# A change to a kernel

A Trainium2 kernel in raw Bass. Each change is traced through the code before it is run; then its result is given, and at the end why.

## The inputs

From the reference program:

~~~python
kernel_name = 'mk_gnn_preln_d4_gnn_r8_c6f7a5'
~~~

The reference program's inputs, by name, type and shape:

~~~text
x: float32 [6250, 96]
src: int32 [200000]
dst: int32 [200000]
edge_attr_32: float32 [200000, 32]
L0_gnn_W_in: float32 [96, 96]
L0_gnn_b_in: float32 [96]
L0_gnn_gcn_W: float32 [3, 96, 96]
L0_gnn_gcn_b: float32 [3, 96]
L0_gnn_W_out: float32 [96, 96]
L0_gnn_b_out: float32 [96]
L1_gnn_W1: float32 [96, 96]
L1_gnn_b1: float32 [96]
L1_gnn_a1: float32 [1]
L1_gnn_W2: float32 [96, 96]
L1_gnn_b2: float32 [96]
L2_gnn_mW1: float32 [128, 96]
L2_gnn_mb1: float32 [96]
L2_gnn_mW2: float32 [96, 96]
L2_gnn_mb2: float32 [96]
L2_gnn_gW1: float32 [128, 96]
L2_gnn_gb1: float32 [96]
L2_gnn_gW2: float32 [96, 1]
L2_gnn_gb2: float32 [1]
L2_gnn_uW1: float32 [192, 96]
L2_gnn_ub1: float32 [96]
L2_gnn_uW2: float32 [96, 96]
L2_gnn_ub2: float32 [96]
L2_gnn_ln_g: float32 [96]
L2_gnn_ln_b: float32 [96]
L3_gnn_qW: float32 [96, 96]
L3_gnn_kW: float32 [96, 96]
L3_gnn_vW: float32 [96, 96]
~~~

## The kernel

This version passes the check below. Parts that the changes do not touch are left out, as marked.

~~~python
from contextlib import ExitStack
import numpy as np
import concourse.bass as bass
from concourse import mybir
F32 = mybir.dt.float32
BF16 = mybir.dt.bfloat16
F16 = mybir.dt.float16
I32 = mybir.dt.int32
ALU = mybir.AluOpType
ACT = mybir.ActivationFunctionType
AX_X = mybir.AxisListType.X
N = 6250
EDGES = 200000
D = 96
ED = 32
HEADS = 4
DH = D // HEADS
P = 128
TILES = -(-N // P)
NPAD = TILES * P
FULL = N // P
REST = N - FULL * P
GRP = 4
GROUPS = -(-TILES // GRP)
# ... lines 25 to 63 left out
assert PER // MARK == HOMES
# ... lines 65 to 67 left out
assert SUB * LAGS <= P
DEPTH = 4
assert QG * SETS == GRPS and QG <= P and E % ROW == 0
# ... lines 71 to 73 left out
BOUNDED = ("W_in_T", "gcn_T0", "gcn_T1", "gcn_T2", "W_out_T", "L1_gnn_W1", "L1_gnn_W2")
HEADS_TOP, HEADS_UNIT = 4.0, 64.0
assert D * HEADS_TOP * HEADS_UNIT < 32768.0
HALF = (TILES + 1) // 2
DEEP = 6
assert TILES % DEEP == 1 and DEEP % 2 == 0
GW = 3 * D
BIASES = ["L0_gnn_b_in", "L0_gnn_b_out", "L1_gnn_b1", "L1_gnn_b2", "L2_gnn_mb1", "L2_gnn_gb1", "L2_gnn_mb2",
          "L2_gnn_ub1", "L2_gnn_ub2", "L2_gnn_ln_g", "L2_gnn_ln_b"]
WEIGHTS = ["W_in_T", "gcn_T0", "gcn_T1", "gcn_T2", "W_out_T", "L1_gnn_W1", "L1_gnn_W2", "mW1_x", "gW1_x",
           "L2_gnn_mW2", "uW1_x", "uW1_a", "L2_gnn_uW2", "L3_gnn_qW", "L3_gnn_kW", "L3_gnn_vW"]
C_ID, C_TRI, C_IOTA = 0, P, 2 * P
# ... lines 86 to 89 left out
C_OPEN = C_BOUND + SETS
C_SPARE = C_OPEN + 1
C_W = C_SPARE + 1
ZERO_ROW = E + 1
# ... lines 94 to 99 stand in the diff
LAG = 3
SLOTS = 4
MT = 7
CHUNKS = TILES // MT
RING = 3
assert CHUNKS * MT == TILES
# ... lines 106 to 108 left out
assert MT - GRP <= GRP and (NPAD - (GROUPS - 1) * SB) * GRP <= SB
HIGH, LOW = float(np.exp(np.float32(10.0))), float(np.exp(np.float32(-10.0)))
def shape_constants():
    c = np.zeros((P, C_W), np.float32)
    c[:, C_ID:C_ID + P] = np.eye(P)
# ... lines 114 to 122 left out
def build(nc, x, src, dst, row_heads, src_rows, dst_rows, edge_t, consts, weights, bias, gcn_b, scalars, gate_w, mg_edge, qk_w, out):
# ... lines 124 to 139 left out
    with ExitStack() as ctx:
# ... lines 141 to 146 left out
        X = sb("X", [P, TILES, D])
        H = sb("H", [P, TILES, D])
        T = sb("T", [P, TILES, D])
        VA = sb("VA", [P, TILES * (D + AW)])
        V = VA[:, 0:TILES * D].rearrange("p (t f) -> p t f", t=TILES)
        AGG = VA[:, TILES * D:].rearrange("p (t f) -> p t f", t=TILES)
        KV = VA[:, 0:TILES * 2 * D].rearrange("p (t f) -> p t f", t=TILES)
        GA = sb("GA", [P, 2 * ROOM * (GW + 2 * D)])
        G = GA[:, 0:2 * U * GW].rearrange("p (h u f) -> p h u f", h=2, u=U)
        A = GA[:, 2 * U * GW:2 * U * (GW + 2 * D)].rearrange("p (h u f) -> p h u f", h=2, u=U)
# ... lines 157 to 162 stand in the diff
        di = [sb(f"di{h}", [CH, U], I32) for h in (0, 1)]
        ai = [sb(f"ai{h}", [CH, U], I32) for h in (0, 1)]
        flags = sb("flags", [CH, 4])
        tops = sb("tops", [P, TILES])
# ... lines 167 to 172 left out
        C = sb("C", [P, C_W])
# ... lines 174 to 176 left out
        B = sb("B", [P, len(BIASES) + 3, D])
# ... lines 178 to 187 left out
        st = sb("st", [P, 5, TILES])
# ... lines 189 to 201 left out
        h_flat = H[:, :, :].rearrange("p t f -> p (t f)")
        v_flat = V[:, :, :].rearrange("p t f -> p (t f)")
# ... lines 204 to 216 left out
        spread = ea_flat[:, 0:6 * TILES].rearrange("p (t k) -> p t k", k=6)
# ... lines 218 to 286 left out
        Vt = GA[:, NPAD:2 * NPAD].rearrange("p (t e f) -> p t e f", t=TILES, e=HEADS)
# ... lines 288 to 294 left out
        after = SLOTS * HEADS * SB
        ident_b = VA[:, after:after + P // 2].bitcast(F16)
# ... lines 297 to 347 left out
        scaled_ready = sem("scaled_ready")
# ... lines 349 to 354 left out
        stats_wanted = sem("stats_wanted")
        stats_ready = sem("stats_ready")
# ... lines 357 to 375 left out
        gelu_wanted = sem("gelu_wanted")
# ... lines 377 to 386 left out
        weighted = onehot_ready
# ... lines 388 to 402 left out
        values_cleared = sem("values_cleared")
# ... lines 404 to 406 left out
        nodes_free = sem("nodes_free")
# ... lines 408 to 424 left out
        def first(i):
# ... lines 426 to 430 left out
        def tiles(eng, body, n):
# ... lines 432 to 445 left out
        def passed(eng, s):
            eng.sem_inc(s, 1)
# ... lines 448 to 470 left out
        def tiles_of(b):
            return range(GRP * b, min(GRP * b + GRP, TILES))
# ... lines 473 to 486 left out
        def _(sp):
            def load(to, of):
                sp.dma_start(to, of).then_inc(inputs_landed, 16)
            sp.dma_start(heads_i, row_heads.unsqueeze(0).to_broadcast((QG, E // ROW))).then_inc(consts_landed, 16)
            sp.dma_start(C[:, :], consts).then_inc(consts_landed, 16)
# ... lines 492 to 496 left out
            sp.dma_start(X[:, 0:FULL, :], by_tile(x[0:FULL * P, :])).then_inc(nodes_in, 16)
            sp.dma_start(X[0:REST, FULL, :], x[FULL * P:N, :]).then_inc(nodes_in, 16)
# ... lines 499 to 515 left out
            def put_tables(k, *tables):
                for g in range(GROUPS):
                    sp.wait_ge(table_ready, (k - 1) * GROUPS + g + 1)
                    group = slice(GRP * g, min(GRP * g + GRP, TILES))
                    for to, of in tables:
                        sp.dma_start(by_tile(to)[:, group, :], of[:, group, :]).then_inc(table_stored, 16)
# ... lines 522 to 612 left out
            def masks(m):
# ... lines 614 to 616 left out
                elif m < RING:
                    sp.wait_ge(nodes_free, 2)
# ... lines 619 to 623 left out
            def put_out(k):
                sp.wait_ge(out_ready, k + 1)
                full = slice(GRP * k, min(GRP * k + GRP, FULL))
                if full.stop > full.start:
                    sp.dma_start(by_tile(out[0:FULL * P, :])[:, full, :], X[:, full, :]).then_inc(out_stored, 16)
            def attention():
                for b in range(GROUPS):
                    for c in range(CHUNKS):
                        masks(b * CHUNKS + c)
                        if c == 5 and b:
                            put_out(b - 1)
                put_out(GROUPS - 1)
                sp.dma_start(out[FULL * P:N, :], X[0:REST, FULL, :]).then_inc(out_stored, 16)
                sp.wait_ge(out_stored, 16 * GROUPS)
            def way(fast):
# ... lines 639 to 662 left out
                for k, piece in enumerate(pieces):
                    sp.wait_ge(out_ready, k + 1)
                    full = slice(piece.start, min(piece.stop, FULL))
                    sp.dma_start(by_tile(out[0:FULL * P, :])[:, full, :], X[:, full, :]).then_inc(out_stored, 16)
                sp.dma_start(out[FULL * P:N, :], X[0:REST, FULL, :]).then_inc(out_stored, 16)
# ... lines 668 to 671 left out
        def _(pool):
# ... lines 673 to 715 left out
            def scatter_pass(n, stored):
                def gathers(h, i):
                    if not first(i):
# ... lines 719 to 744 left out
                with pool.Fori(1, ITER) as i:
                    gathers(0, i)
                    scatters(1, i + (-1))
                    gathers(1, i)
# ... lines 749 to 765 stand in the diff
                    op = pool.tensor_tensor(X[:, group, :], X[:, group, :], H[:, group, :], ALU.add)
                op.then_inc(nodes_free, 1)
                for n in range(len(STEPS_A)):
                    for pair in (0, 1):
                        e = slot[n % SLOTS][:, 2 * pair:2 * pair + 2, 0:cols_of(n)]
                        pool.wait_ge(exps_ready, 3 * n + 2 * pair + 1)
                        pool.tensor_scalar(e, e, HIGH, LOW, ALU.min, ALU.max).then_inc(clipped, 1)
            def way(fast):
                if fast:
                    add_biases()
                    sum_pass()
                    attention()
# ... lines 778 to 786 left out
        def _(pe):
            pe.wait_ge(inputs_landed, 16 * n_inputs)
            pe.wait_ge(consts_landed, 32)
            ident = C[:, C_ID:C_ID + P]
            at = {}
            def turn_limits(step):
# ... lines 793 to 798 left out
                else:
                    mm = pe.matmul(p_top[:, 2 * P:2 * P + 4], C[0:1, C_TRI:C_TRI + P], limits[0:1, 2:6], start=True,
                                   stop=True)
                mm.then_inc(flags_summed, 1)
            def first_layer():
                def turn(g):
                    pe.wait_ge(nodes_ready, g + 1)
                    wait(pe, hT_ready, g - 1)
                    for t in tiles_of(g):
# ... lines 808 to 947 left out
            def join_weights():
# ... lines 949 to 951 left out
                pe.transpose(p_tr[k % 2][0:D, P:2 * P], B[:, BIASES.index("L2_gnn_mb2"), :], ident).then_inc(turned, 1)
# ... lines 953 to 980 left out
            def update_nodes():
# ... lines 982 to 997 left out
                for g in range(GROUPS + 1):
                    if g < GROUPS:
                        pe.wait_ge(ends_landed[g], 16 * len(tiles_of(g)))
# ... lines 1001 to 1077 left out
            def dense_heads(h_in):
                assert at["stage"] + 1 == FAST_STAGES
                pe.wait_ge(weights_landed, 16)
                def turn(g):
                    k = at["turn"] + g
                    pe.wait_ge(nodes_ready, FAST_STAGES + g)
                    wait(pe, hT_ready, k - 1)
                    for t in tiles_of(g):
                        o = (t - GRP * g) * P
                        mm = pe.transpose(p_tr[k % 2][0:D, o:o + P], h_in[:, t, 0:D], ident)
                    mm.then_inc(turned, 1)
                turn(0)
                for g in range(GROUPS):
                    if g + 1 < GROUPS:
                        turn(g + 1)
                    k = at["turn"] + g
                    pe.wait_ge(hT_ready, k + 1)
                    wait(pe, q_ready, g - 1)
                    wait(pe, k_ready, g - 1)
                    for c in (0, 1):
                        mm = pe.matmul(p_e[2 * (g % 2) + c][:, 0:across(g)], Wqk[:, c, :], hT[:, k % 2, 0:across(g)],
                                       start=True, stop=True)
                    mm.then_inc(turned_ready, 1)
                    wait(pe, product_used, at["mm"] - 1)
                    for t in tiles_of(g):
                        o = t - GRP * g
                        mm = pe.matmul(p_mm[at["mm"] % 2][:, o * D:(o + 1) * D], hT[:, k % 2, o * P:(o + 1) * P],
                                       W[:, WEIGHTS.index("L3_gnn_vW"), :], start=True, stop=True)
                    mm.then_inc(product, 1)
                    at["mm"] += 1
                at["turn"] += GROUPS
            def attention():
# ... lines 1110 to 1166 left out
                pe.wait_ge(values_cleared, 3)
# ... lines 1168 to 1178 left out
            def way(fast):
                at.update(turn=GROUPS, mm=GROUPS, stage=GROUPS)
                def convolution(n):
                    if not fast:
# ... lines 1183 to 1187 left out
                if not fast:
                    degrees()
                for n in range(3):
                    if n:
                        dense(H, [f"gcn_T{n}"], by_group=fast and n == 1, scaled=fast)
                    else:
                        second_layer(fast)
                    convolution(n)
                dense(H, ["W_out_T"])
                dense(H, ["L1_gnn_W1"], by_group=True)
                convolution(3)
                dense(H, ["L1_gnn_W2"], scaled=fast)
                convolution(4)
                dense(H, ["mW1_x", "gW1_x"], by_group=True)
                if fast:
                    join_weights()
                    sum_pass()
                else:
                    dense(H, ["uW1_x"])
                    scatter_pass(GATE)
                    dense(AGG, ["L2_gnn_mW2"])
                    dense(V, ["uW1_a"])
                if not fast:
                    dense(T, ["L2_gnn_uW2"])
                if fast:
                    dense_heads(H)
                    attention()
                else:
                    dense(H, ["L3_gnn_qW", "L3_gnn_kW", "L3_gnn_vW"], by_group=True)
                    scatter_pass(ATTEND)
            both_ways(pe, way)
# ... lines 1219 to 1228 stand in the diff
                    op = act.activation(H[:, t, :], X[:, t, :], ACT.Square, bias=st[:, 3, t:t + 1],
                                        accum_out=st[:, 0, t:t + 1])
                op.then_inc(stats_ready, 1)
                at.update(root=1)
                root()
            def first_layer():
                act.wait_ge(stats_wanted, 3)
                def scaled(g):
                    for t in tiles_of(g):
                        op = act.activation(H[:, t, :], X[:, t, :], ACT.Relu, bias=st[:, 4, t:t + 1],
                                            scale=st[:, 2, t:t + 1])
                        if t == 0:
                            op.then_inc(stats_ready, 1)
# ... lines 1242 to 1244 left out
                for g in range(GROUPS):
# ... lines 1246 to 1253 left out
                    act.activation(hT_all[:, g * SB:g * SB + across(g)], p_mm[g % 2][0:D, 0:across(g)], ACT.Relu,
                                   bias=b_in[:, 0:1]).then_inc(product_used, 1)
            def first_part(g, mm, n):
                act.wait_ge(product_used, mm + max(g, 1) + 1)
                group = slice(GRP * g, min(GRP * g + GRP, TILES))
                act.activation(parts[:, group, 0, :], T[:, group, :], ACT.Identity, scale=scales[:, n, 0:1]
# ... lines 1260 to 1285 left out
            def move_counts():
# ... lines 1287 to 1302 left out
                def spread(d, b):
# ... lines 1304 to 1311 left out
                def take_sums(d, b):
# ... lines 1313 to 1316 left out
                    act.activation(terms[:, b, :, :].rearrange("p k f -> p (k f)"), p_tr[b][:, 0:PARTS * D],
                                   ACT.Identity, scale=dinv_s[:, bass.ds(d, 1)]).then_inc(conv_used, 1)
# ... lines 1319 to 1346 left out
            def update_nodes():
                before = at["turn"], at["mm"]
                def keep(width, cols):
                    k = at["turn"]
                    act.wait_ge(turned, k + 1)
                    if k - before[0] >= 2:
                        act.wait_ge(product, before[1] + k - before[0] - 1)
                    act.activation(hT_sums[0:width, k % 2, 0:cols], p_tr[k % 2][0:width, 0:cols], ACT.Copy
                                   ).then_inc(hT_ready, 1)
                    at["turn"] += 1
                for g in range(GROUPS + 1):
                    if g < GROUPS:
                        keep(MW, across(g))
                    if g:
                        keep(D, across(g - 1))
                    if g < GROUPS:
                        at["mm"] += 1
                        group = slice(GRP * g, GRP * g + len(tiles_of(g)))
                        act.wait_ge(product_used, at["mm"])
# ... lines 1366 to 1371 stand in the diff
                for g in range(GROUPS):
                    for t in tiles_of(g):
                        op = act.activation(H[:, t, :], V[:, t, :], ACT.Identity, bias=st[:, 4, t:t + 1],
                                            scale=st[:, 2, t:t + 1])
                        if t == 0:
                            op.then_inc(stats_ready, 1)
                    op.then_inc(scaled_ready, 1)
            def gate(n, to):
                act.wait_ge(logit_ready, n + 1)
                act.activation(to, small[:, 0, 0:U], ACT.Sigmoid, bias=sc[0:CH, 1:2]).then_inc(gate_ready, 1)
            def sum_pass():
                def gate_of(n):
                    act.wait_ge(logit_ready, n + 1)
                    act.activation(gates, small[:, 0, 0:U], ACT.Tanh, bias=half_bias, scale=0.5).then_inc(gate_ready, 1)
# ... lines 1386 to 1396 left out
                def keep(g):
                    k = at["turn"]
                    act.wait_ge(turned, k + 1)
                    if g >= 2:
                        act.wait_ge(product, own + g - 1)
                    act.activation(hT[:, k % 2, 0:across(g)], p_tr[k % 2][0:D, 0:across(g)], ACT.Copy
                                   ).then_inc(hT_ready, 1)
                    at["turn"] += 1
                def move(g):
                    n_t = len(tiles_of(g))
# ... lines 1407 to 1410 left out
                for g in range(GROUPS + 1):
                    if g < GROUPS:
                        keep(g)
# ... lines 1414 to 1418 left out
            def scatter_pass(n):
                base = n * 2 * ITER
                def body(i):
                    for h in (0, 1):
# ... lines 1423 to 1434 left out
                            cp = act.activation(R[:, h, 4 * k:4 * k + n_u, 0:width(n)],
                                                p_c[k][0:CH, :].rearrange("p (u f) -> p u f", u=4)[:, 0:n_u, 0:width(n)],
                                                ACT.Copy)
# ... lines 1438 to 1444 stand in the diff
                        act.wait_ge(product, at["mm"] + g - 1)
# ... lines 1446 to 1456 stand in the diff
                    cols = cols_of(n)
                    e = slot[n % SLOTS][:, :, 0:cols]
                    act.wait_ge(scores_ready, 2 * n + 1)
                    wait(act, summed, n - SLOTS + 1)
                    act.activation(e[:, 0:2, :], p_pair[:, :, 0:cols], ACT.Exp, scale=HEADS_UNIT ** -2).then_inc(exps_ready, 1)
                    act.wait_ge(scores_ready, 2 * n + 2)
                    act.activation(e[:, 2, :], p_e[2][:, 0:cols], ACT.Exp, scale=HEADS_UNIT ** -2).then_inc(exps_ready, 1)
                    if b and n == FIRST_A[b] + LAG:
                        keep_heads(b - 1, n)
                    act.activation(e[:, 3, :], p_last[n % 2][:, 0:cols], ACT.Exp, scale=HEADS_UNIT ** -2).then_inc(exps_ready, 1)
                    if b and n == FIRST_A[b] + LAG - 1:
                        move_heads(b - 1)
                move_heads(GROUPS - 1)
                keep_heads(GROUPS - 1, len(STEPS_A) + LAG)
# ... lines 1471 to 1480 left out
            def way(fast):
                at.update(turn=GROUPS, mm=GROUPS, root=stats_first)
                def convolution(n):
                    if not fast:
# ... lines 1485 to 1487 left out
                root()
                second_layer(fast)
                for n in range(3):
                    if n:
                        dense(cast=fast, n=n)
                    convolution(n)
                dense()
                root()
                dense(cast=fast, of=ACT.Relu, n=3)
                convolution(3)
                dense(cast=fast, n=4)
                convolution(4)
                root()
                dense(2)
                if fast:
# ... lines 1503 to 1505 left out
                else:
                    dense()
                    scatter_pass(GATE)
                    dense()
                    dense()
# ... lines 1511 to 1523 stand in the diff
        @block.vector
        def _(dve):
            at = {}
            nodes = [P, TILES, D]
            agg = AGG[:, :, 0:D]
            def per_node(ap):
                return ap.unsqueeze(2).to_broadcast(nodes)
            def bias_index(name):
                return BIASES.index(name) if name in BIASES else len(BIASES) + int(name)
            def per_feature(name):
                return B[:, bias_index(name), :].unsqueeze(1).to_broadcast(nodes)
            dve.memset(key_d[:, 0:LAGS], -1).then_inc(keys_cleared, 1)
            dve.memset(key_d[:, LAGS + STEPS:wide], 1 << 30).then_inc(keys_cleared, 1)
            dve.memset(X[:, FULL, :], 0.0).then_inc(bd_cleared, 1)
# ... lines 1538 to 1557 left out
            dve.tensor_reduce(st[:, 3, :], X[:, :, :], AX_X, ALU.add)
            dve.drain()
            dve.tensor_scalar(st[:, 3, :], st[:, 3, :], -1.0 / D, None, ALU.mult).then_inc(stats_wanted, 1)
# ... lines 1561 to 1588 left out
            def rsqrt(plus, times=None):
                at["root"] += 1
                if times is None:
                    dve.tensor_scalar(st[:, 0, :], st[:, 0, :], plus, None, ALU.add).then_inc(stats_wanted, 1)
                else:
                    dve.tensor_scalar(st[:, 0, :], st[:, 0, :], times, plus, ALU.mult, ALU.add).then_inc(stats_wanted, 1)
                dve.drain()
                dve.wait_ge(stats_ready, at["root"])
# ... lines 1597 to 1606 left out
            def invert_spread():
                dve.wait_ge(stats_ready, 1)
# ... lines 1609 to 1612 left out
                dve.tensor_tensor(st[:, 4, :], st[:, 3, :], st[:, 2, :], ALU.mult).then_inc(stats_wanted, 1)
# ... lines 1614 to 1662 left out
            def bound_weights(step):
                inner = limits[0:1, 0:1]
                if step == 0:
                    first = WEIGHTS.index(BOUNDED[0])
# ... lines 1667 to 1706 left out
            def prepare_lists(s):
# ... lines 1708 to 1718 left out
                dve.sem_inc(lists_ready, 1)
            def mark_pairs():
# ... lines 1721 to 1748 left out
                dve.sem_inc(conv_used, 1)
                dve.sem_inc(terms_added, 2)
# ... lines 1751 to 1772 left out
            def degrees():
# ... lines 1774 to 1782 left out
                def onehots(i):
                    for h in (0, 1):
                        if not first(i):
                            dve.wait_ge(onehot_used, i * 2 + (h - 1))
                        dve.tensor_tensor(lo_bits[h][:, :, :],
                                          dst_lo[:, at_batch(i, h)].unsqueeze(2).to_broadcast([CH, U, P]),
                                          C[0:CH, C_IOTA:C_IOTA + P].unsqueeze(1).to_broadcast([CH, U, P]),
                                          ALU.is_equal)
                        dve.tensor_tensor(hi_bits[h][:, :, 0:TILES],
                                          dst_hi[:, at_batch(i, h)].unsqueeze(2).to_broadcast([CH, U, TILES]),
                                          C[0:CH, C_IOTA:C_IOTA + TILES].unsqueeze(1).to_broadcast([CH, U, TILES]),
# ... lines 1794 to 1800 left out
                dve.tensor_copy(st[:, 4, :], p_e[2][:, 0:TILES])
                dve.memset(st[:, 0, :], 1.0)
                dve.drain()
                dve.tensor_tensor_scan(st[:, 3, :], st[:, 0, :], st[:, 4, :], 0.0, ALU.mult, ALU.add)
                dve.drain()
                dve.tensor_tensor(st[:, 3, :], st[:, 3, :], st[:, 4, :], ALU.subtract)
                dve.drain()
                dve.tensor_tensor(st[:, 3, :], st[:, 3, :], p_e[1][:, 0:TILES], ALU.add)
                dve.drain()
                dve.tensor_scalar(ends[:, :], st[:, 3, :], -1.0, 0.0, ALU.add, ALU.max)
                dve.drain()
            def measure(of, one):
                dve.bn_stats(out=spread[:, one, :].rearrange("p o k -> p (o k)"),
                             in_=of[:, one, :].rearrange("p o f -> p (o f)"))
            def measure_group(of, g):
                dve.drain()
                for t in tiles_of(g):
                    measure(of, slice(t, t + 1))
            def invert_spreads():
                evens, odds = spread[:, :, 1], spread[:, :, 4]
                dve.drain()
                dve.tensor_tensor(st[:, 3, :], evens, odds, ALU.add)
                dve.tensor_tensor(st[:, 2, :], evens, odds, ALU.subtract)
                dve.tensor_tensor(st[:, 0, :], spread[:, :, 2], spread[:, :, 5], ALU.add)
                dve.drain()
                dve.tensor_scalar(st[:, 3, :], st[:, 3, :], 0.5, None, ALU.mult)
                dve.tensor_tensor(st[:, 2, :], st[:, 2, :], st[:, 2, :], ALU.mult)
                dve.drain()
                dve.scalar_tensor_tensor(out=st[:, 0, :], in0=st[:, 2, :], scalar=D / 4.0, in1=st[:, 0, :], op0=ALU.mult,
# ... lines 1830 to 1835 stand in the diff
                                           ALU.mult)
                op.then_inc(nodes_ready, 1)
            def norm_group(g):
                group = slice(GRP * g, GRP * g + len(tiles_of(g)))
                def pair(k):
                    return st[:, k, group].unsqueeze(2).to_broadcast([P, len(tiles_of(g)), D])
                dve.tensor_tensor(H[:, group, :], X[:, group, :], pair(3), ALU.subtract)
                dve.drain()
                dve.scalar_tensor_tensor(out=H[:, group, :], in0=H[:, group, :], scalar=0.0, in1=pair(2), op0=ALU.max,
                                         op1=ALU.mult).then_inc(nodes_ready, 1)
            def split_group(g, n):
                group = slice(GRP * g, min(GRP * g + GRP, TILES))
                dve.wait_ge(cast_ready, n * GROUPS + g + 1)
                dve.scalar_tensor_tensor(out=parts[:, group, 1, :], in0=T[:, group, :], scalar=scales[:, n, 0:1],
                                         in1=parts[:, group, 0, :], op0=ALU.mult, op1=ALU.subtract).then_inc(parts_ready, 1)
# ... lines 1851 to 1865 left out
            def dense(tos, ready=False, biases=None, factor=None, base=None, table=False,
                      split=None, listed=False, ahead=None, behind=None):
                if ready:
                    dve.sem_inc(nodes_ready, 1)
                if ahead:
                    for g in range(AHEAD):
                        ahead(g)
                for g in range(GROUPS):
                    for tiles_in in bank_tiles(g, len(tos)):
                        dve.wait_ge(product, at["mm"] + 1)
                        n_t = len(tiles_in)
                        group = slice(tiles_in.start, tiles_in.stop)
# ... lines 1878 to 1894 left out
                    if table:
                        dve.drain()
                        dve.sem_inc(table_ready, 1)
# ... lines 1898 to 1914 left out
            def own_part(one, bias_name):
                dve.scalar_tensor_tensor(out=T[:, one, :], in0=T[:, one, :], scalar=dinv[:, one],
                                         in1=B[:, bias_index(bias_name), :].unsqueeze(1), op0=ALU.mult, op1=ALU.add)
            def finish_tile(one, held, used, finish):
                sums = tile_sums
                dve.scalar_tensor_tensor(out=sums, in0=held[:, 0:D].unsqueeze(1), scalar=dinv_s[:, one], in1=T[:, one, :],
                                         op0=ALU.mult, op1=ALU.add)
                dve.drain()
                dve.scalar_tensor_tensor(out=sums, in0=held[:, D:2 * D].unsqueeze(1), scalar=dinv_s[:, one], in1=sums,
# ... lines 1924 to 1927 left out
            def adjacency(n, bias_name, finish):
                m = n - 1
                if m == 0:
                    add_feature(X[:, :, :], "L0_gnn_b_out")
                def tile(d, b, r):
# ... lines 1933 to 1936 left out
                    if n in (1, 3):
                        dve.tensor_reduce(tops[:, bass.ds(d, 1)], H[:, bass.ds(d, 1), :], AX_X, ALU.max,
# ... lines 1939 to 1951 left out
            def gated(n, hid, row, gate):
                dve.tensor_tensor(M[:, :, 0:D], hid[:, :, D:2 * D],
                                  row.unsqueeze(1).to_broadcast([CH, U, D]), ALU.mult)
                dve.drain()
                dve.tensor_reduce(small[:, 0, 0:U], M[:, :, 0:D], AX_X, ALU.add).then_inc(logit_ready, 1)
                dve.wait_ge(gate_ready, n + 1)
                dve.tensor_tensor(M[:, :, 0:D], hid[:, :, 0:D], gate.unsqueeze(2).to_broadcast([CH, U, D]), ALU.mult)
                return dve.tensor_copy(M[:, :, D:MW], gate.unsqueeze(2))
            def sum_pass():
                dve.tensor_copy(gate_row, gw2[0:CH, :])
                dve.tensor_scalar(half_bias, sc[0:CH, 1:2], 0.5, None, ALU.mult)
                dve.drain()
                for n in range(BATCHES):
                    h = n % 2
# ... lines 1966 to 1968 left out
                    dve.tensor_tensor(M[:, :, 0:D], hid[:, :, D:2 * D], gate_row.unsqueeze(1).to_broadcast([CH, U, D]),
# ... lines 1970 to 1973 left out
                    dve.scalar_tensor_tensor(out=M[:, :, 0:D], in0=gates.unsqueeze(2).to_broadcast([CH, U, D]), scalar=1.0,
                                             in1=hid[:, :, 0:D], op0=ALU.add, op1=ALU.mult)
                    dve.tensor_scalar(M[:, :, D:MW], gates.unsqueeze(2), 1.0, None, ALU.add)
                    for j in range(U):
# ... lines 1978 to 1984 left out
                        op = dve.scalar_tensor_tensor(out=R[:, h, j, 0:MW], in0=before, scalar=keep[:, step:step + 1],
# ... lines 1986 to 1990 left out
                add_feature(H[:, :, :], "L2_gnn_ub2")
                dve.drain()
                for g in range(GROUPS + 1):
                    if g < GROUPS:
                        n_t = len(tiles_of(g))
# ... lines 1996 to 2000 left out
                    if g:
                        n_t = len(tiles_of(g - 1))
                        group = slice(GRP * (g - 1), GRP * (g - 1) + n_t)
                        dve.wait_ge(product, at["mm"] + 1)
                        dve.tensor_tensor(V[:, group, :], p_mm[at["mm"] % 2][:, 0:n_t * D].rearrange(
# ... lines 2006 to 2011 stand in the diff
                dve.wait_ge(lists_landed[h], (i + (n * ITER + 1)) * 32)
                dve.wait_ge(krow_landed[h], i * 16 + (n * ITER * 16 + 16))
                if not first(i):
                    dve.wait_ge(comb_ready, i * 2 + (h - 1 + n * 2 * ITER))
                wait_scattered(dve, n, i, h)
                dve.tensor_tensor(same[h], krow[:, h, :, :], key[:, :].unsqueeze(2).to_broadcast([CH, U, CH]),
                                  ALU.is_equal)
                dve.drain()
                dve.tensor_tensor(stmp, same[h],
                                  C[0:CH, C_BEFORE:C_BEFORE + CH].unsqueeze(1).to_broadcast([CH, U, CH]), ALU.mult)
                dve.drain()
                dve.tensor_reduce(small[:, 2, 0:U], stmp, AX_X, ALU.max)
                dve.tensor_scalar(small[:, 3, 0:U], key[:, :], C[0:CH, C_TRASH:C_TRASH + 1], -1.0, ALU.subtract,
# ... lines 2025 to 2029 left out
            def attend(i, h):
# ... lines 2031 to 2039 left out
                return dve.tensor_tensor(M[:, :, 0:D].rearrange("p u (e f) -> p u e f", e=HEADS),
                                         v.rearrange("p u (e f) -> p u e f", e=HEADS),
                                         M[:, :, D:AW].unsqueeze(3).to_broadcast([CH, U, HEADS, DH]), ALU.mult)
            def finish_attention(piece):
# ... lines 2044 to 2046 left out
                dve.reciprocal(weights_sum, weights_sum)
                dve.drain()
                for e in range(HEADS):
                    part = AGG[:, piece, e * DH:(e + 1) * DH]
                    dve.tensor_tensor(part, part, AGG[:, piece, D + e:D + e + 1].to_broadcast(
                        [P, piece.stop - piece.start, DH]), ALU.mult)
                dve.drain()
                dve.tensor_tensor(X[:, piece, :], X[:, piece, :], AGG[:, piece, 0:D], ALU.add).then_inc(out_ready, 1)
            def scatter_pass(n):
                dve.wait_ge(table_stored, 16 * GROUPS * (n + 1 if n < CONVS else CONVS + 2 if n == GATE else CONVS + 4))
                def body(i):
                    for h in (0, 1):
# ... lines 2059 to 2070 left out
                        dve.sem_inc(msg_ready, 1)
                        dve.sem_inc(gathered_used[h], 1)
                turns(dve, body)
                for k, piece in enumerate(pieces):
                    dve.wait_ge(acc_landed[k], 16 * ACCS * (n + 1))
                    cols = slice(piece.start * AW, piece.stop * AW)
# ... lines 2077 to 2079 left out
                    if n == ATTEND:
                        finish_attention(piece)
                if n < ATTEND:
                    dve.memset(g_flat, 0.0).then_inc(zeros_wanted, 1)
# ... lines 2084 to 2090 stand in the diff
                    for k, (to, ready) in enumerate(((qT[g][:, :, 0:across(g)], q_ready), (kT[:, :, nodes], k_ready))):
                        dve.wait_ge(firsts_ready, 2 * g + k + 1)
                        dve.scalar_tensor_tensor(out=to[:, 1, :], in0=p_e[2 * (g % 2) + k][:, 0:across(g)],
                                                 scalar=HEADS_UNIT, in1=to[:, 0, :], op0=ALU.mult,
                                                 op1=ALU.subtract).then_inc(ready, 1)
                    dve.wait_ge(product, at["mm"] + 1)
                    dve.tensor_copy(Vt[:, GRP * g:GRP * g + n_t, :, 0:DH],
# ... lines 2098 to 2105 stand in the diff
                sums = heads_t[:, 0:n_t * P].rearrange("p (t e f) -> p t e f", t=n_t, e=HEADS)
                of = X[:, GRP * b:GRP * b + n_t, :]
                dve.drain()
                if part == 0:
                    dve.wait_ge(heads_used, b + 1)
                    dve.tensor_scalar(rec[:, 0:n_t, :], sums[:, :, :, DH], 1e-8, None, ALU.add)
                if part == 1:
                    dve.reciprocal(rec[:, 0:n_t, :], rec[:, 0:n_t, :])
                if part == 2:
                    dve.tensor_tensor(done_t[:, 0:n_t, :].rearrange("p t (e f) -> p t e f", e=HEADS), sums[:, :, :, 0:DH],
                                      rec[:, 0:n_t, :].unsqueeze(3).to_broadcast([P, n_t, HEADS, DH]), ALU.mult)
                if part == 3:
                    dve.tensor_tensor(of, of, done_t[:, 0:n_t, :], ALU.add).then_inc(out_ready, 1)
            def attention():
                for n, (b, ds) in enumerate(STEPS_A):
                    dve.wait_ge(mask_ready, n + 1)
                    for pair in (0, 1):
                        e = slot[n % SLOTS][:, 2 * pair:2 * pair + 2, 0:cols_of(n)]
                        dve.wait_ge(clipped, 2 * n + pair + 1)
                        dve.tensor_tensor(e, e, p_mm[n % 2][:, 0:cols_of(n)].unsqueeze(1).to_broadcast(
                            [P, 2, cols_of(n)]), ALU.mult).then_inc(weighed, 1)
                    if b and LAG <= n - FIRST_A[b] < LAG + 4:
                        finish_heads(b - 1, n - FIRST_A[b] - LAG)
                for part in range(4):
                    finish_heads(GROUPS - 1, part)
            def way(fast):
                at.update(mm=GROUPS, root=stats_first, table=0)
                def convolution(n, bias_name, finish, ahead=None):
                    dense([T], factor=dinv, table=not fast, split=n if fast else None, listed=fast and n == 0, ahead=ahead)
                    if fast:
# ... lines 2136 to 2165 left out
                for n in range(3):
                    convolution(n, str(n), relu_step)
                    if not fast or n:
                        dve.drain()
                        dve.sem_inc(nodes_ready, 1)
                dense([X], base=X, behind=lambda g: measure_group(X, g))
                invert_spreads()
                def prelu(of, tmp):
                    dve.tensor_scalar(tmp[:, of, :], sums_of(of), 0.0, sc[:, 0:1], ALU.min, ALU.mult)
                    dve.drain()
                    dve.scalar_tensor_tensor(out=H[:, of, :], in0=sums_of(of), scalar=0.0, in1=tmp[:, of, :],
# ... lines 2177 to 2179 left out
                dve.sem_inc(nodes_ready, 1)
                def to_x(of, tmp):
                    dve.tensor_tensor(X[:, of, :], X[:, of, :], sums_of(of), ALU.add)
                    dve.drain()
                    for one in [of] if fast else [slice(t, t + 1) for t in range(TILES)]:
                        measure(X, one)
                convolution(4, "L1_gnn_b2", to_x)
                if fast:
                    dve.sem_inc(nodes_settled, 1)
                invert_spreads()
                dense([T, V], biases=["L2_gnn_mb1", "L2_gnn_gb1"], table=True, ahead=norm_group)
                if fast:
# ... lines 2192 to 2196 left out
                else:
                    dve.wait_ge(table_stored, 16 * GROUPS * (CONVS + 2))
                    dense([T], ready=True, biases=["L2_gnn_ub1"])
                    add_feature(H[:, :, :], "L2_gnn_ub2")
                add_feature(X[:, :, :], "L2_gnn_ln_b")
                dve.drain()
                if fast:
                    sum_pass()
                    dve.sem_inc(gelu_wanted, 1)
                else:
                    scatter_pass(GATE)
                    dve.sem_inc(nodes_ready, 1)
                    gates_bias = a_flat[:, 0:TILES * D].rearrange("p (t f) -> p t f", t=TILES)
                    dve.tensor_tensor(gates_bias, per_node(AGG[:, :, D:MW].rearrange("p t f -> p (t f)")),
                                      per_feature("L2_gnn_mb2"), ALU.mult)
                    dve.drain()
                    dense([V], base=gates_bias)
                    dense([T], ready=True, base=T)
# ... lines 2215 to 2241 stand in the diff
            both_ways(dve, way)
def kernel(**inputs):
    import concourse.bacc as _bacc
# ... lines 2245 to 2255 left out
    arrays = {
# ... lines 2257 to 2262 left out
        "bias": np.stack([a[k] for k in BIASES]),
# ... lines 2264 to 2267 left out
        "qk_w": np.stack([np.pad(a[k].reshape(D, HEADS, DH), ((0, 0), (0, 0), (0, HW - DH))).reshape(D, P)
# ... lines 2269 to 2280 left out
~~~

## The check

Each version is built for the chip and then run in the instruction-level simulator with its race detector on. The run must end, and the outputs must be finite and agree with the reference within bounds. A version can fail by a data race, a semaphore race, a deadlock, NaN or inf, wrong values, a read of memory that it has not written, or a refusal by the build. The simulator fills memory that was never written with NaN and refuses most reads of bytes that still belong to an earlier tile.

## Change 1, to the kernel above

~~~diff
--- before.py
+++ after.py
@@ -94,6 +94,13 @@
 CONVS = 5
 GATE, ATTEND = CONVS, CONVS + 1
 AHEAD = 3
+EARLY = 5
+ROOT_AT = EARLY + 1
+LATE_ROOT = 3
+SCALE_AT = EARLY + 3
+SUM_AT = EARLY + 5
+LATE_SUMS = {0: (6, 7, 8), 1: (9, 10), 2: (11, 12)}
+assert SCALE_AT + EARLY <= GROUPS
 FAST_STAGES = 4 + 4 * GROUPS
 HW = 32
 SB = GRP * P
@@ -157,6 +164,7 @@
         R = sb("R", [CH, 2, U, AW])
         Mr = sb("M", [CH, ROOM, AW])
         M = Mr[:, 0:U, :]
+        early, late = range(0, EARLY), range(EARLY, GROUPS)
         EA = sb("EA", [P, 2, UG, CH])
         keep = sb("keep", [CH, STEPS])
         si = [sb(f"si{h}", [CH, U], I32) for h in (0, 1)]
@@ -749,17 +757,17 @@
                     scatters(0, i)
                 scatters(1, ITER - 1)
             def attention():
-                pool.wait_ge(gelu_wanted, 1)
-                pool.memset(Vt[:, :, :, DH + 1:], 0.0).then_inc(values_cleared, 1)
-                pool.tensor_copy(ident_b, C[:, C_ID:C_ID + P]).then_inc(values_cleared, 1)
-                pool.drain()
-                pool.memset(Vt[:, :, :, DH:DH + 1], 1.0).then_inc(values_cleared, 1)
                 for g in range(GROUPS):
                     n_t = len(tiles_of(g))
                     group = slice(GRP * g, GRP * g + n_t)
                     pool.wait_ge(scaled_ready, g + 1)
                     pool.tensor_tensor(H[:, group, :], H[:, group, :], B[:, BIASES.index("L2_gnn_ln_g"), :].unsqueeze(1)
                                        .to_broadcast([P, n_t, D]), ALU.mult).then_inc(weighted, 1)
+                pool.wait_ge(gelu_wanted, 1)
+                pool.memset(Vt[:, :, :, DH + 1:], 0.0).then_inc(values_cleared, 1)
+                pool.tensor_copy(ident_b, C[:, C_ID:C_ID + P]).then_inc(values_cleared, 1)
+                pool.drain()
+                pool.memset(Vt[:, :, :, DH:DH + 1], 1.0).then_inc(values_cleared, 1)
                 for g in range(GROUPS):
                     group = slice(GRP * g, GRP * g + len(tiles_of(g)))
                     pool.wait_ge(nodes_ready, FAST_STAGES + g)
@@ -1219,10 +1227,11 @@
         @block.scalar
         def _(act):
             at = {}
-            def root():
+            def root(tiles=range(GROUPS)):
+                s = slice(GRP * tiles.start, min(GRP * tiles.stop, TILES))
                 at["root"] += 1
                 act.wait_ge(stats_wanted, at["root"])
-                act.activation(st[:, 1, :], st[:, 0, :], ACT.Sqrt).then_inc(stats_ready, 1)
+                act.activation(st[:, 1, s], st[:, 0, s], ACT.Sqrt).then_inc(stats_ready, 1)
             def norm_nodes():
                 act.wait_ge(stats_wanted, 1)
                 for t in range(TILES):
@@ -1366,6 +1375,20 @@
                         act.activation(T[:, group, :], T[:, group, :], ACT.Gelu).then_inc(gelu_nodes, 1)
                     if g:
                         at["mm"] += 1
+                    if g == ROOT_AT:
+                        root(early)
+                    if SCALE_AT <= g < SCALE_AT + EARLY:
+                        scale_group(g - SCALE_AT, first=g == SCALE_AT)
+            def scale_group(g, first):
+                if first:
+                    at["root"] += 1
+                    act.wait_ge(stats_wanted, at["root"])
+                for t in tiles_of(g):
+                    op = act.activation(H[:, t, :], V[:, t, :], ACT.Identity, bias=st[:, 4, t:t + 1],
+                                        scale=st[:, 2, t:t + 1])
+                    if first and t == GRP * g:
+                        op.then_inc(stats_ready, 1)
+                op.then_inc(scaled_ready, 1)
             def scale_nodes():
                 at["root"] += 1
                 act.wait_ge(stats_wanted, at["root"])
@@ -1438,7 +1461,7 @@
                         cp.then_inc(comb_ready, 1)
                 turns(act, body)
             def dense_heads():
-                for g in range(GROUPS):
+                def keep(g):
                     k = at["turn"]
                     act.wait_ge(turned, k + 1)
                     if g >= 2:
@@ -1446,11 +1469,21 @@
                     act.activation(hT[:, k % 2, 0:across(g)], p_tr[k % 2][0:D, 0:across(g)], ACT.Copy
                                    ).then_inc(hT_ready, 1)
                     at["turn"] += 1
+                for g in range(EARLY, EARLY + 3):
+                    scale_group(g, first=g == EARLY)
+                keep(0)
+                for g in range(GROUPS):
+                    if g + 1 < GROUPS:
+                        keep(g + 1)
                     act.wait_ge(turned_ready, g + 1)
                     act.activation(qT[g][:, 0, 0:across(g)], p_e[2 * (g % 2)][:, 0:across(g)], ACT.Identity,
                                    scale=HEADS_UNIT).then_inc(firsts_ready, 1)
                     act.activation(kT[:, 0, g * SB:g * SB + across(g)], p_e[2 * (g % 2) + 1][:, 0:across(g)], ACT.Identity,
                                    scale=HEADS_UNIT).then_inc(firsts_ready, 1)
+                    for n in range(EARLY + 3 + 2 * g, min(EARLY + 5 + 2 * g, GROUPS)):
+                        scale_group(n, first=False)
+                    if g == LATE_ROOT:
+                        root(late)
                 at["mm"] += GROUPS
             def attention():
                 for n, (b, ds) in enumerate(STEPS_A):
@@ -1511,13 +1544,15 @@
                     act.wait_ge(gelu_wanted, 1)
                     act.activation(T[:, :, :], T[:, :, :], ACT.Gelu).then_inc(gelu_nodes, 1)
                     dense()
-                root()
-                scale_nodes()
-                root()
                 if fast:
+                    root(late)
+                    root(early)
                     dense_heads()
                     attention()
                 else:
+                    root()
+                    scale_nodes()
+                    root()
                     dense(3)
                     scatter_pass(ATTEND)
             both_ways(act, way)
@@ -1830,6 +1865,46 @@
                                          op1=ALU.add)
                 dve.drain()
                 rsqrt(1e-5, 1.0 / D)
+            def ask_spread(tiles):
+                s = slice(GRP * tiles.start, min(GRP * tiles.stop, TILES))
+                evens, odds = spread[:, s, 1], spread[:, s, 4]
+                dve.drain()
+                dve.tensor_tensor(st[:, 3, s], evens, odds, ALU.add)
+                dve.tensor_tensor(st[:, 2, s], evens, odds, ALU.subtract)
+                dve.tensor_tensor(st[:, 0, s], spread[:, s, 2], spread[:, s, 5], ALU.add)
+                dve.drain()
+                dve.tensor_scalar(st[:, 3, s], st[:, 3, s], 0.5, None, ALU.mult)
+                dve.tensor_tensor(st[:, 2, s], st[:, 2, s], st[:, 2, s], ALU.mult)
+                dve.drain()
+                dve.scalar_tensor_tensor(out=st[:, 0, s], in0=st[:, 2, s], scalar=D / 4.0, in1=st[:, 0, s], op0=ALU.mult,
+                                         op1=ALU.add)
+                dve.drain()
+                at["root"] += 1
+                dve.tensor_scalar(st[:, 0, s], st[:, 0, s], 1.0 / D, 1e-5, ALU.mult, ALU.add).then_inc(stats_wanted, 1)
+                return at["root"]
+            def take_spread(tiles, asked):
+                s = slice(GRP * tiles.start, min(GRP * tiles.stop, TILES))
+                dve.wait_ge(stats_ready, asked)
+                dve.reciprocal(st[:, 2, s], st[:, 1, s])
+                dve.drain()
+                dve.tensor_tensor(st[:, 1, s], st[:, 2, s], st[:, 2, s], ALU.mult)
+                dve.drain()
+                dve.tensor_tensor(st[:, 1, s], st[:, 1, s], st[:, 0, s], ALU.mult)
+                dve.drain()
+                dve.tensor_scalar(st[:, 1, s], st[:, 1, s], -0.5, 1.5, ALU.mult, ALU.add)
+                dve.drain()
+                dve.tensor_tensor(st[:, 2, s], st[:, 2, s], st[:, 1, s], ALU.mult)
+                dve.drain()
+            def want_scaled(tiles):
+                s = slice(GRP * tiles.start, min(GRP * tiles.stop, TILES))
+                at["root"] += 1
+                dve.scalar_tensor_tensor(out=st[:, 4, s], in0=st[:, 3, s], scalar=-1.0, in1=st[:, 2, s], op0=ALU.mult,
+                                         op1=ALU.mult).then_inc(stats_wanted, 1)
+            def add_normed(g):
+                group = slice(GRP * g, GRP * g + len(tiles_of(g)))
+                dve.wait_ge(weighted, g + 1)
+                dve.tensor_tensor(X[:, group, :], X[:, group, :], H[:, group, :], ALU.add)
+                measure_group(X, g)
             def centre_tiles(g):
                 for t in tiles_of(g):
                     op = dve.tensor_scalar(H[:, t, :], X[:, t, :], st[:, 3, t:t + 1], st[:, 2, t:t + 1], ALU.subtract,
@@ -2006,6 +2081,13 @@
                             "p (t f) -> p t f", t=n_t), H[:, group, :], ALU.add).then_inc(product_used, 1)
                         at["mm"] += 1
                         measure_group(V, g - 1)
+                    if g == EARLY:
+                        asked = ask_spread(early)
+                    if g == SCALE_AT - 1:
+                        take_spread(early, asked)
+                        want_scaled(early)
+                    if SUM_AT <= g < SUM_AT + EARLY:
+                        add_normed(g - SUM_AT)
                 dve.drain()
             def leaders(n, i, h):
                 key = si[h] if n == ATTEND else di[h]
@@ -2084,7 +2166,7 @@
             def dense_heads():
                 for g in range(AHEAD):
                     norm_group(g)
-                dve.wait_ge(values_cleared, 3)
+                add_normed(EARLY)
                 for g in range(GROUPS):
                     n_t = len(tiles_of(g))
                     nodes = slice(g * SB, g * SB + across(g))
@@ -2098,8 +2180,18 @@
                                     p_mm[at["mm"] % 2][:, 0:n_t * D].rearrange("p (t e f) -> p t e f", t=n_t, e=HEADS)
                                     ).then_inc(product_used, 1)
                     at["mm"] += 1
-                    if g + AHEAD < GROUPS:
+                    if g + AHEAD < EARLY:
                         norm_group(g + AHEAD)
+                    for n in LATE_SUMS.get(g, ()):
+                        add_normed(n)
+                    if g == LATE_ROOT - 1:
+                        asked = ask_spread(late)
+                    if g == LATE_ROOT:
+                        take_spread(late, asked)
+                        norm_group(EARLY)
+                    if g >= LATE_ROOT and g + AHEAD < GROUPS:
+                        norm_group(g + AHEAD)
+                dve.wait_ge(values_cleared, 3)
                 dve.drain()
             def finish_heads(b, part):
                 n_t = len(tiles_of(b))
@@ -2215,27 +2307,31 @@
                     dve.sem_inc(gelu_wanted, 1)
                     dve.wait_ge(gelu_nodes, 1)
                     dense([V], ready=True, base=H, behind=lambda g: measure_group(V, g))
+                if fast:
+                    asked_late = ask_spread(late)
+                    for g in range(GROUPS + 1 - SUM_AT, EARLY):
+                        add_normed(g)
+                    asked_early = ask_spread(early)
+                    take_spread(late, asked_late)
+                    want_scaled(late)
+                    take_spread(early, asked_early)
+                    dense_heads()
+                    dve.sem_inc(nodes_free, 1)
+                    attention()
+                    return
                 invert_spreads()
                 at["root"] += 1
                 dve.scalar_tensor_tensor(out=st[:, 4, :], in0=st[:, 3, :], scalar=-1.0, in1=st[:, 2, :], op0=ALU.mult,
                                          op1=ALU.mult).then_inc(stats_wanted, 1)
                 for g in range(GROUPS):
                     group = slice(GRP * g, GRP * g + len(tiles_of(g)))
-                    if fast:
-                        dve.wait_ge(weighted, g + 1)
-                    else:
-                        dve.wait_ge(scaled_ready, g + 1)
-                        dve.tensor_tensor(H[:, group, :], H[:, group, :], B[:, bias_index("L2_gnn_ln_g"), :].unsqueeze(1)
-                                          .to_broadcast([P, len(tiles_of(g)), D]), ALU.mult)
-                        dve.drain()
+                    dve.wait_ge(scaled_ready, g + 1)
+                    dve.tensor_tensor(H[:, group, :], H[:, group, :], B[:, bias_index("L2_gnn_ln_g"), :].unsqueeze(1)
+                                      .to_broadcast([P, len(tiles_of(g)), D]), ALU.mult)
+                    dve.drain()
                     dve.tensor_tensor(X[:, group, :], X[:, group, :], H[:, group, :], ALU.add)
                     measure_group(X, g)
                 invert_spreads()
-                if fast:
-                    dense_heads()
-                    dve.sem_inc(nodes_free, 1)
-                    attention()
-                    return
                 dense([T, KV[:, :, 0:D], KV[:, :, D:2 * D]], table=True, ahead=norm_group)
                 add_to_x(H[:, :, :])
                 scatter_pass(ATTEND)
~~~

### Trace

1. The hunks, in order.
   - Constants: EARLY=5, ROOT_AT=6, LATE_ROOT=3, SCALE_AT=8, SUM_AT=10, LATE_SUMS.
   - `early`=groups 0..4 (tiles 0..19), `late`=groups 5..12 (tiles 20..48).
   - Pool `attention`: the H multiply loop moves ahead of the `gelu_wanted` wait, the Vt memsets and the `ident_b` copy.
   - Scalar `root`: takes a column range of `st`.
   - Scalar `update_nodes`: gains `root(early)` and `scale_group` 0..4.
   - Scalar `dense_heads`: a `keep` one group ahead, late `scale_group`s and `root(late)`.
   - Scalar `way`: new order for the fast path; the slow path keeps its calls.
   - Vector: `ask_spread`, `take_spread`, `want_scaled`, `add_normed`, calls in the update loop, `dense_heads` and `way`; the `values_cleared` wait moves to the end.

2. Root numbering, with r the count before. Vector asks early r+1, `want_scaled(early)` r+2, ask late r+3, ask early r+4, `want_scaled(late)` r+5, ask late r+6. Scalar runs `root(early)` r+1, `scale_group(0, first)` r+2, `root(late)` r+3, `root(early)` r+4, `scale_group(5, first)` r+5, `root(late)` r+6. Each adds one to `stats_ready`. The `first` groups, 0 and 5, have four tiles, so their `stats_ready` and `scaled_ready` increments sit on different instructions. The numbers and ranges agree.

3. Update loop, g=0..13. At g=5 Vector has measured V of groups 0..4, exactly `early`. `ask_spread` drains first. Scalar meets `root(early)` at g=6, after its work for g=6. Vector's first half of g=6 does not need that root. At g=7 Vector takes it and wants the scale; Scalar's g=8 Gelu waits on `product_used` from Vector's g=8, whose way there needs, of Scalar's new calls, only the g=6 root. At g=10 Vector waits `weighted` 1, from Scalar g=8 and Pool. At g=13 it waits 4, from Scalar g=11. After the loop `range(14-10, 5)` gives group 4, scaled at Scalar g=12. No cycle appears.

4. Does Pool reach its multiply in time? With `gelu_wanted` first it would wait for the end of Vector's `sum_pass`, while Vector at g=10 waits for Pool. The moved loop has no `gelu_wanted` before it. Pool's own `sum_pass` is left out; no printed line makes it wait for Vector's g≥10.

5. Does `scale_group` overwrite H still in use? Vector reads H of group g-1 as the addend at g. The want at r+2 follows Vector's g=7, so H groups 0..6 are consumed, and groups 0..4 are written. The late want follows the whole loop. V of `early` was written by g=5. The H accesses on the printed lines are ordered; Tensor's hidden lines in `update_nodes` cannot be settled here.

6. `st` and `spread` columns. The second `ask_spread(early)` overwrites rows 2 and 3 that Scalar used as scale and source of bias. It follows `add_normed(4)`, whose `weighted` 5 follows all five early scales. The late X measurements overwrite `spread` only after `ask_spread(late)` r+3 on the same engine. In `dense_heads`, the last late sums 11 and 12 precede the ask at g=2, with `weighted` 13 behind every late scale. Row 1 alternates between engines under stats_wanted/stats_ready, and `late` and `early` columns are disjoint. The Trainium skill's VectorE page says that the pipeline flush does not secure a same-engine read after write; the new functions place `drain` between dependent steps, and `measure_group` drains before reading X.

7. `dense_heads` on Vector: norms 0,1,2 first, 3 at g=0, 4 at g=1, 5 and 6 at g=3, 7 at g=4, and 12 at g=9. Each group is normed once and in order. Tensor issues `turn(g+1)` before the matmuls of g. At g=3 it needs norm 4, there since Vector g=1. At g=4 it needs norm 5, given after Vector g=3, which needs only Tensor's and Scalar's g=3. That closes.

8. Late sums against Scalar: scales 5,6,7 come before `keep(0)`; then 8,9 at g=0, 10,11 at g=1, 12 at g=2. Vector wants 5 before its loop, 6,7,8 at g=0, 9,10 at g=1, 11,12 at g=2. Scalar g=0 needs `turned` 2 from norm 1, already issued. Scalar g=2 calls `keep(3)`, which needs norm 3; Vector issues it before its sums at g=0. Scalar g=3 needs norm 4, then `root(late)` needs the ask from Vector g=2. Vector g=3 takes `firsts_ready`, which Scalar posts before that root. No cycle.

9. `keep(g+1)` ahead: it overwrites the hT slot of g-1 and waits `product` at mm+g, which counts group g-1's product. `at["mm"]` stays constant in the loop. The qk matmuls of g-1 precede that product, and the skill's tensor page says that matmuls complete in program order. `p_tr` slots are guarded by Tensor's `hT_ready` wait. For g=12 no further keep runs, so all 13 keeps occur.

10. The moved `values_cleared` wait. Vector now writes `Vt[..., 0:DH]`, columns 0..23, possibly while Pool clears DH+1.. and sets DH. The bytes are disjoint. Tensor waits for 3 before attention, and Vector waits for 3 before `nodes_free`. `ident_b` at column 8192 of VA lies past V's 49*96=4704, so late V reads are unharmed, and AGG there is finished once `gelu_wanted` is given.

11. Late V and `spread` now live into `dense_heads`. Does qT or kT alias them? The definitions are left out. Vt is GA columns NPAD to 2*NPAD; the places of kT and qT cannot be settled. No printed line puts them on V or on EA. Masks 1 and 2 wait for `nodes_free` 2, hence after H is done.

12. Pool's second loop adds H to X after `nodes_ready` for that group. Vector's last use of X for that group before attention is the norm that gives the increment. The H multiply of the group was ordered by `weighted` before the norm wrote H.

13. Forecast: semaphore counts, group order and column ranges all agree, and the fast path keeps its `nodes_ready` total. The riskiest new access is Vector's interleaved Vt write beside Pool's memset, closed by the disjoint ranges 0:DH, DH:DH+1 and DH+1:. Hidden aliases of qT are the remaining doubt. A pass is expected.

Verdict before the run: it passes the check (chance of passing: 80 in 100).

### Result

The version passed the check. It also gave the right result on a Trainium2 chip.

## Why change 1 passed

A near version failed with a data race:

~~~text
RaceCondition: Single-core race (core 0)
WRITE(st) without proper synchronization with prior op READ(st) which is Activation instruction #2214, but this WRITE is only synchronized with Activation instructions through #2213.
Prior Instruction I-43692 : ACT Activation wait:S[stats_wanted]>=9 out=[dt.float32@st_set+49:[[245, 128], [1, 49]]] in=[dt.float32@st_set:[[245, 128], [1, 49]], 0, 1, 0] func=ActivationFunctionType.Sqrt  update:S[stats_ready]++1
Current Instruction I-54672 : DVE TensorTensor out=[dt.float32@st_set:[[245, 128], [1, 20]]] in=[dt.float32@EA_set+2:[[1024, 128], [6, 20]], dt.float32@EA_set+5:[[1024, 128], [6, 20]]] op=AluOpType.add 
~~~

From that version to this one (the hunks that bear on the fault; 3 others are left out):

~~~diff
--- before.py
+++ after.py
@@ -165,4 +165,5 @@
         Mr = sb("M", [CH, ROOM, AW])
         M = Mr[:, 0:U, :]
+        early, late = range(0, EARLY), range(EARLY, GROUPS)
         EA = sb("EA", [P, 2, UG, CH])
         keep = sb("keep", [CH, STEPS])
@@ -1227,8 +1228,9 @@
         def _(act):
             at = {}
-            def root():
+            def root(tiles=range(GROUPS)):
+                s = slice(GRP * tiles.start, min(GRP * tiles.stop, TILES))
                 at["root"] += 1
                 act.wait_ge(stats_wanted, at["root"])
-                act.activation(st[:, 1, :], st[:, 0, :], ACT.Sqrt).then_inc(stats_ready, 1)
+                act.activation(st[:, 1, s], st[:, 0, s], ACT.Sqrt).then_inc(stats_ready, 1)
             def norm_nodes():
                 act.wait_ge(stats_wanted, 1)
@@ -1543,10 +1545,11 @@
                     act.activation(T[:, :, :], T[:, :, :], ACT.Gelu).then_inc(gelu_nodes, 1)
                     dense()
-                root()
                 if fast:
-                    root()
+                    root(late)
+                    root(early)
                     dense_heads()
                     attention()
                 else:
+                    root()
                     scale_nodes()
                     root()
~~~

The riskiest place is row 0 of `st` in Vector's `way`. Vector calls `asked_late = ask_spread(late)`, then `add_normed(4)`, then `ask_spread(early)`. It waits on `stats_ready` only in `take_spread(late, asked_late)`, after the second ask. So Scalar's Sqrt for the late request may still be reading row 0 while Vector rewrites row 0 for the early groups.

Column ranges keep this right. `root(late)` reads `st[:, 0, s]` and writes `st[:, 1, s]` over columns 20 to 48. `ask_spread(early)` writes columns 0 to 19.

The near version called plain `root()`, whose Sqrt took `st[:, 0, :]`. The message names both sides. The prior read is a Sqrt over `[1, 49]` from `st_set`, with output at `st_set+49`. The unordered write covers `[1, 20]` at `st_set`, from `EA_set+2` and `EA_set+5`. That is `dve.tensor_tensor(st[:, 0, s], spread[:, s, 2], spread[:, s, 5], ALU.add)`.

The wait for `weighted` orders Vector behind the early scales, not behind this later Sqrt. The deciding rule, from the message, is that a write overlapping another engine's earlier read needs a synchronisation covering that read. Compute accesses of two engines to SBUF, such as these to `st`, need none where their ranges do not overlap. The version passed the simulator and, separately, was right on a chip.

The trace in hindsight. The deciding material is in steps 2 and 6: the root order, and "`late` and `early` columns are disjoint". Step 6 applied that to row 1 and named rows 2 and 3 for the second `ask_spread(early)`. It never tested that call's write to row 0 against the pending Sqrt's read, which is the pair in the near version's message. Step 13 ranked the Vt write as riskiest instead, so the forecast rested on only part of the real reason. Steps 4, 5 and 11 left doubts about Pool's `sum_pass`, Tensor's hidden lines and the places of qT and kT. The pass shows no fault from them in the checked run. Step 3 also relied on Vector's `product_used` increment in the first half of the update loop, which is left out; Scalar's wait for it is printed.

To carry over. When a whole-row statistics request is split into two that may be pending together, compare the column range of each engine's read and write in every shared row. Include the row the requester rewrites before it waits for the first answer.
